# A change to a kernel

A Trainium2 kernel in raw Bass. Each change is traced through the code before it is run; then its result is given, and at the end why.

## The inputs

From the reference program:

~~~python
kernel_name = 'mk_gnn_preln_d4_gnn_r8_eb46f0'
~~~

The reference program's inputs, by name, type and shape:

~~~text
x: float32 [12500, 32]
src: int32 [400000]
dst: int32 [400000]
edge_attr_10: float32 [400000, 10]
edge_attr_3: float32 [400000, 3]
edge_attr_32: float32 [400000, 32]
edge_attr_4: float32 [400000, 4]
edge_attr_8: float32 [400000, 8]
edge_weight: float32 [400000]
L0_gnn_eps: float32 [1]
L1_gnn_W1: float32 [10, 16]
L1_gnn_W2: float32 [16, 896]
L3_gnn_fc_w1: float32 [8, 256]
L3_gnn_fc_w2: float32 [256, 256]
~~~

## The kernel

This version passes the check below. Parts that the changes do not touch are left out, as marked.

~~~python
from contextlib import ExitStack
import concourse.bass as bass
from concourse import mybir
F32 = mybir.dt.float32
BF16 = mybir.dt.bfloat16
I32 = mybir.dt.int32
ALU = mybir.AluOpType
ACT = mybir.ActivationFunctionType
AX = mybir.AxisListType
N, D, E = 12500, 32, 400000
P = 128
T = 5
GE = P * T
G = E // GE
NP, NJ = 125, N // 125
EJ = E // NP
UNROLL = 4
PEEL = G - (G - 2 * UNROLL + 3) // UNROLL * UNROLL
TRASH = P
WIN = 32
# ... lines 21 to 33 left out
EMB_ROWS = (EMB1 + EMB3) * T
SPLIT = 3
SUM1, MSG1 = 64, 96
EPS = 1e-5
TANH_GAIN = 1.593
class Group:
    def __init__(self, base, i=None):
        self.base, self.i = base, i
    def slot(self, n):
        return self.base % n
    def times(self, per, more=0):
        at = per * self.base + more
        return at if self.i is None else self.i * (per * UNROLL) + at
    def turn(self, n):
        at = self.base // n
        return at if self.i is None else self.i * (UNROLL // n) + at
def wait_count(eng, sem, count):
    if isinstance(count, int) and count <= 0:
        return
    eng.wait_ge(sem, count)
# ... lines 54 to 65 left out
class Sems:
    def __init__(self, nc, prefix):
        self.nc, self.prefix, self.made = nc, prefix, {}
# ... lines 69 to 78 left out
        sb = lambda name, shape, dt=F32: ctx.enter_context(nc.sbuf_tensor(name, shape, dt))
        zeros = sb("zeros", [P, 2 * D])
        vec = sb("vec", [NP, EJ * 3])
# ... lines 82 to 160 left out
        sb = lambda name, shape, dt=F32: ctx.enter_context(nc.sbuf_tensor(f"L{layer}_{name}", shape, dt))
# ... lines 162 to 246 left out
def edge_pass(nc, a, layer):
# ... lines 248 to 251 left out
    width = {"e32": 32, "unit": 3, "weight": 1, "e4": 4}
    emb = {1: EMB1, 3: EMB3}.get(layer)
# ... lines 254 to 257 left out
    with ExitStack() as ctx:
        sem = a["sems"][layer]
        sb = lambda name, shape, dt=F32: ctx.enter_context(nc.sbuf_tensor(f"g{layer}_{name}", shape, dt))
        ps = lambda name, shape, dt=F32: ctx.enter_context(nc.psum_tensor(f"g{layer}_{name}", shape, dt))
        idx = {n: [sb(f"i_{n}{s}", [P, T], I32) for s in range(UNROLL)] for n in ("src", "dst")}
# ... lines 263 to 266 left out
        msg = [sb(f"msg{s}", [P, T, D]) for s in range(2)] if layer != 2 else got["dst"]
# ... lines 268 to 270 left out
        earlier = sb("earlier", [P, T, P])
        idxf = sb("idxf", [P, T])
        repeat = sb("repeat", [P, T])
        before = sb("before", [P, P])
# ... lines 275 to 277 left out
        gathered = [sem(f"gathered{s}") for s in range(2)]
        scattered = [sem(f"scattered{s}") for s in range(2)]
        v, load_used, got_used, same_ready, slot_ready, msg_ready, sum_ready, summed_ready, const, const2, weights_in, weights_ready = (
# ... lines 281 to 293 left out
        if layer == 1:
            w1 = sb("w1", [EMB1, HID1])
            w2_in = sb("w2_in", [HID1, 7, MUL1, OUT1])
            w2 = sb("w2", [HID1, 1024])
            vec_w = sb("vec_w", [HID1, MUL1, OUT1])
            vec_w_ready = sem("vec_w_ready")
            ht = [sb(f"ht{s}", [HID1, GE]) for s in range(2)]
# ... lines 301 to 310 left out
            p_h = ps("p_h", [HID1, 1024])
            p_w = [ps(f"p_w{s}", [P, 1024]) for s in range(2)]
        if layer == 3:
            w1 = sb("w1", [EMB3, HID3])
            w2_in = sb("w2_in", [P, 2, 4, MUL3, MUL3])
            w2 = sb("w2", [P, 2, 256])
            ht = [sb(f"ht{s}", [P, 2, GE]) for s in range(2)]
# ... lines 318 to 320 left out
            prods = sb("prods", [P, T, 128])
# ... lines 322 to 326 left out
            p_h = [ps(f"p_h{k}", [P, 1024]) for k in range(2)]
            p_w = ps("p_w", [P, 3 * 512])
        if emb:
            h_mm, ht_ready, w_mm, w_used, red_ready, gate_ready = (
                sem(n) for n in ("h_mm", "ht_ready", "w_mm", "w_used", "red_ready", "gate_ready"))
# ... lines 332 to 358 left out
        def _(pool):
# ... lines 360 to 367 left out
            def gather(g):
# ... lines 369 to 373 left out
                for n in gathers:
                    for t in range(T):
# ... lines 376 to 378 left out
                        ).then_inc(gathered[s2], 16)
# ... lines 380 to 399 left out
            for s in range(2):
                pool.wait_ge(scattered[s], SCATTERED * ((G + 1 - s) // 2))
        @block.vector
        def _(dve):
# ... lines 404 to 430 left out
            def body(g):
# ... lines 432 to 457 left out
                dve.wait_ge(gathered[s2], g.turn(2) * GATHERED + GATHERED)
                if layer == 0:
                    link(vec.tensor_add(got["src"][s2][:], got["src"][s2][:], attr["e32"][s][:]))
                    vec.tensor_scalar_max(msg[s2][:], got["src"][s2][:], 0.0).then_inc(msg_ready, 1)
                    dve.wait_ge(msg_ready, g.times(1, 1))
# ... lines 463 to 466 left out
                if layer == 1:
# ... lines 468 to 474 left out
                    for t in range(T):
                        b = (g.base * T + t) % 2
                        dve.wait_ge(w_mm, g.times(T, t + 1))
                        vec.tensor_mul(prod[:, t, :].rearrange("p (o u) -> p o u", u=32), p_w[b][:, 0:768].rearrange("p (o u) -> p o u", u=32),
                                       spread(u32[:, t, :], [P, 24, 32], 1))
                        vec.tensor_tensor(prodv[:, t, :].rearrange("p (k w u) -> p k w u", w=8, u=16),
                                          spread(p_w[b][:, 768:896].rearrange("p (w u) -> p w u", u=16), [P, 3, 8, 16], 1),
                                          spread(v16[:, t, :, :].rearrange("p u k -> p k u"), [P, 3, 8, 16], 2), ALU.mult
                                          ).then_inc(w_used, 1)
                    dve.wait_ge(w_used, g.times(T, T))
                    vec.tensor_reduce(red[:], prod[:].rearrange("p t (o u) -> p t o u", u=32), AX.X, ALU.add).then_inc(red_ready, 1)
# ... lines 486 to 495 left out
                    vec.tensor_scalar_mul(msg[s2][:, :, 8:32], vout[:].rearrange("p t w k -> p t (w k)"), 0.25).then_inc(msg_ready, 1)
                    dve.wait_ge(msg_ready, g.times(1, 1))
                    vec.sem_inc(got_used)
                    vec.sem_inc(load_used)
                if layer == 3:
# ... lines 501 to 506 left out
                    dve.wait_ge(w_mm, g.times(1, 1))
                    pw = p_w[:, 0:1280].rearrange("p (t c) -> p t c", c=256)
# ... lines 509 to 516 left out
                    ins.then_inc(w_used, 1)
                    dve.wait_ge(w_used, g.times(1, 1))
# ... lines 519 to 524 left out
                    vec.tensor_add(msg[s2][:, :, 8:32].rearrange("p t (w k) -> p t w k", k=3), vout[:],
                                   rv[:].rearrange("p (t k) w -> p t w k", k=3)).then_inc(msg_ready, 1)
                    dve.wait_ge(msg_ready, g.times(1, 1))
# ... lines 528 to 535 left out
        def _(pe):
            def sum_repeats(g):
                s2 = g.slot(2)
                pe.wait_ge(same_ready, g.times(1, 1))
                if layer == 2:
                    pe.wait_ge(gathered[s2], g.turn(2) * GATHERED + GATHERED)
                else:
                    pe.wait_ge(msg_ready, g.times(1, 1))
# ... lines 544 to 551 left out
            def body(g):
                s, s2 = g.slot(UNROLL), g.slot(2)
                if layer == 1:
                    pe.wait_ge(loaded[s], g.turn(UNROLL) * LOADS + LOADS)
                    wait_count(pe, ht_ready, g.times(1))
# ... lines 557 to 559 left out
                    last.then_inc(h_mm, 1)
                    pe.wait_ge(ht_ready, g.times(1, 1))
                    for t in range(T):
# ... lines 563 to 565 left out
                        wait_count(pe, w_used, g.times(T, t - 1))
# ... lines 567 to 569 left out
                        last.then_inc(w_mm, 1)
                elif layer == 3:
                    pe.wait_ge(loaded[s], g.turn(UNROLL) * LOADS + LOADS)
                    wait_count(pe, ht_ready, g.times(1))
# ... lines 574 to 577 left out
                    last.then_inc(h_mm, 1)
                    if g.base >= 1:
                        sum_repeats(Group(g.base - 1, g.i))
                    pe.wait_ge(ht_ready, g.times(1, 1))
                    wait_count(pe, w_used, g.times(1))
# ... lines 583 to 586 left out
                    last.then_inc(w_mm, 1)
                else:
                    sum_repeats(g)
            if emb:
# ... lines 591 to 595 left out
            if emb:
                sum_repeats(Group(G - 1))
# ... lines 598 to 601 left out
        def _(act):
# ... lines 603 to 608 left out
            def body(g):
                s2 = g.slot(2)
                if layer == 1:
                    act.wait_ge(h_mm, g.times(1, 1))
                    wait_count(act, w_mm, g.times(T, -T))
                    nc.scalar.activation(ht[s2][:], p_h[:, 0:GE], ACT.Relu,
                                         scale=0.2 ** 0.5 / 4.0).then_inc(ht_ready, 1)
# ... lines 616 to 618 left out
                    wait_count(act, msg_ready, g.times(1, -1))
                    nc.scalar.activation(gate[s2][:], red[:, :, 0:16], ACT.Tanh, scale=1.0 / 32 ** 0.5).then_inc(gate_ready, 1)
                elif layer == 3:
                    act.wait_ge(h_mm, g.times(1, 1))
                    wait_count(act, w_mm, g.times(1, -1))
                    for k in range(2):
                        last = nc.scalar.activation(ht[s2][:, k, :], p_h[k][:, 0:GE], ACT.Relu,
                                                    scale=0.5 / 16.0 * (1.0 / 128.0) ** 0.5 / (E / N) ** 0.5)
                    last.then_inc(ht_ready, 1)
                    if g.base >= 1:
                        copy_sums(Group(g.base - 1, g.i))
                else:
                    copy_sums(g)
# ... lines 632 to 639 stand in the diff
    for step in range(WARM):
        body(plain(step))
    with eng.Fori(0, (G - WARM) // UNROLL) as i:
        for c in range(UNROLL):
            body(lambda k, c=c: Group(WARM + c - k, i))
    for step in range(G, G + DEPTH):
        body(plain(step))
assert (G - WARM) % UNROLL == 0 and WARM > DEPTH + UNROLL
def done(eng, sem, g):
    eng.wait_ge(sem, g.times(1, 1))
def free(eng, sem, g, slots):
    wait_count(eng, sem, g.times(1, 1 - slots))
# ... lines 652 to 656 left out
def window_setup(nc, a):
    with ExitStack() as ctx:
        sem = Sems(nc, "win")
        sb = lambda name, shape, dt=F32: ctx.enter_context(nc.sbuf_tensor(f"win_{name}", shape, dt))
        GP = G // NP
        dst = sb("dst", [NP, GP, GE], I32)
        row = sb("row", [NP, GP, GE], I32)
# ... lines 664 to 666 left out
        negrel = sb("negrel", [NP, GP, GE])
        rel_row = sb("rel_row", [NP, GP, GE], BF16)
        spans = sb("spans", [1, G])
# ... lines 670 to 690 left out
        def _(dve):
# ... lines 692 to 694 left out
            vec.tensor_reduce(low[:], dst[:], AX.X, ALU.min).then_inc(v, 1)
            vec.tensor_reduce(high[:], dst[:], AX.X, ALU.max).then_inc(v, 1)
# ... lines 697 to 699 left out
            vec.tensor_tensor(negrel[:], spread(low[:], [NP, GP, GE], 2), dst[:], ALU.subtract).then_inc(v, 1)
            vec.tensor_tensor(rel_row[:], row[:], spread(low[:], [NP, GP, GE], 2), ALU.subtract).then_inc(v, 1)
            dve.wait_ge(back, 32)
            vec.tensor_reduce(a["widest"][:], spans[:], AX.X, ALU.max).then_inc(widest_ready, 1)
    sem.clear()
def pair_setup(nc, a):
    CHUNKS, BLOCKS = 10, PAIRS // NP // 10
    PIECES = ((0, 2), (2, 4), (4, BLOCKS))
    GATHERED = 16 * BLOCKS
    with ExitStack() as ctx:
        sem = Sems(nc, "pair")
        sb, ps = tensors(nc, ctx, "pair")
# ... lines 712 to 788 left out
        def _(dve):
# ... lines 790 to 802 left out
            def search(c):
                dve.wait_ge(heads_in[c % 2], (c // 2 + 1) * GATHERED)
                link(vec.tensor_tensor(under[:], heads[c % 2][:], spread(node[:, blocks(c)], [NP, BLOCKS, HEADS], 2), ALU.is_lt))
                vec.tensor_reduce(place[:, blocks(c)], under[:], AX.X, ALU.add).then_inc(counted, 1)
# ... lines 807 to 811 left out
            def columns(c):
# ... lines 813 to 828 left out
                vec.scalar_tensor_tensor(row_f[s][:], inside[:], -float(OUTSIDE), row_f[s][:], ALU.mult, ALU.add).then_inc(split_ready, 1)
# ... lines 830 to 835 left out
            vec.tensor_reduce(total[:], count[:], AX.X, ALU.add).then_inc(total_ready, 1)
# ... lines 837 to 863 left out
def window_sums(nc, a, layer):
    with ExitStack() as ctx:
        sem = a["sems"][layer]
        PARTS, PJ = 4, NJ // 4
        p_all = ctx.enter_context(nc.psum_tensor(f"f{layer}_sums", [NP, NJ * D], F32)) if layer != 1 else None
# ... lines 869 to 874 left out
        rows = D if layer != 2 else 3 * D
        nodes = a["acc_t"][:, 0:N].rearrange("d (p j) -> d p j", j=NJ)
        @block.tensor
        def _(pe):
# ... lines 879 to 883 left out
            for c in range(PARTS):
                if c >= 2:
                    pe.wait_ge(taken, c - 1)
                for j in range(PJ):
                    bank, at = j // 7, j % 7 * 64
# ... lines 889 to 891 left out
            for c in range(PARTS):
                pe.wait_ge(taken, PARTS - 1 + c if c < 2 else PARTS + c - 1)
                for j in range(PJ):
                    bank, at = j // 16, j % 16 * D
# ... lines 896 to 899 left out
        def _(dve):
            vec = nc.vector
            if layer != 1:
                dve.wait_ge(turned, 1)
                vec.tensor_copy(a["sums_sb"][:], p_all[:]).then_inc(copied, 1)
# ... lines 905 to 908 left out
            for c in range(PARTS):
# ... lines 910 to 918 left out
                vec.tensor_reduce(mixed_sum[c % 2][:], mix[c % 2][:].rearrange("p j k (w u) -> p j k w u", u=8), AX.X, ALU.add).then_inc(mixed, 1)
                dve.wait_ge(mixed, c + 1)
                vec.tensor_copy(sums[:, c * PJ:(c + 1) * PJ, 8:D].rearrange("p j (w k) -> p j k w", k=3), mixed_sum[c % 2][:]).then_inc(copied, 1)
            for c in range(PARTS):
# ... lines 923 to 925 left out
                for bank in range(2):
                    j0, j1 = 16 * bank, min(16 * bank + 16, PJ)
                    own = p_part[:, c % 2, bank, 0:(j1 - j0) * D].rearrange("p (j d) -> p j d", d=D)
# ... lines 929 to 933 left out
def table_sums(nc, a, layer):
    with ExitStack() as ctx:
# ... lines 936 to 940 left out
        def _(sp):
            for t in range(T):
                sp.dma_start(parts[t][:], a["acc"][layer][t][0:N, :].rearrange("(p j) d -> p (j d)", p=NP)).then_inc(sums_in, 16)
# ... lines 944 to 949 left out
def clear_tables(nc, a, layer):
    with ExitStack() as ctx:
# ... lines 952 to 956 left out
        def _(pool):
            pool.memset(zeros[:], 0.0).then_inc(zeroed, 1)
        @block.sync
        def _(sp):
            sp.wait_ge(zeroed, 1)
            for rows in a["acc"][layer]:
                sp.dma_start(rows[0:N, :].rearrange("(p r) d -> p (r d)", p=NP), zeros[0:NP, :]).then_inc(zero_out, 16)
# ... lines 964 to 974 stand in the diff
        dist = self.dist[g.slot(2)]
        free(act, self.hot_ready, g, 2)
        for t in range(T):
# ... lines 978 to 999 stand in the diff
def window_pass_0(nc, a):
    LOADS, GATHERED = 16 * 3, 16 * T
    PIECES = ((0, 2), (2, 4), (4, 5))
# ... lines 1003 to 1009 stand in the diff
        rows = [sb(f"rows{s}", [P, T, D]) for s in range(UNROLL)]
        msg = [sb(f"msg{s}", [P, T, D]) for s in range(2)]
        pair = [sb(f"pair{s}", [P, PAIRS_G, 2]) for s in range(UNROLL)]
        hot_row = [sb(f"hot_row{s}", [P, PAIRS_G, P], BF16) for s in range(2)]
        hot_lo = [sb(f"hot_lo{s}", [P, PAIRS_G, SRC_LO], BF16) for s in range(2)]
        counts = [sb(f"counts{s}", [P, PAIRS_G, SRC_LO], BF16) for s in range(UNROLL)]
        emb = [sb(f"emb{s}", [EMB_ROWS, P]) for s in range(UNROLL)]
# ... lines 1017 to 1021 left out
        p_deg = ps("p_deg", [P, SRC_LO])
        p_count = ps("p_count", [P, 5, 512])
        p_iota = ps("p_iota", [P, P + SRC_LO])
        loaded = [sem(f"loaded{s}") for s in range(UNROLL)]
        idx_in = [sem(f"idx_in{s}") for s in range(UNROLL)]
        gathered = [sem(f"gathered{s}") for s in range(UNROLL)]
# ... lines 1028 to 1031 left out
        iota_ready, pair_hot_ready, count_mm, count_moved, added, msg_ready, zero_ready, deg_ready, deg_moved, deg_turned, deg_copied, deg_out = (
            sem(n) for n in ("iota_ready", "pair_hot_ready", "count_mm", "count_moved", "added", "msg_ready", "zero_ready",
# ... lines 1034 to 1036 left out
        def _(sp):
            def step(at):
                if g := at(0):
                    s, k = g.slot(UNROLL), g.times(1)
                    fetched(sp, gathered, g, GATHERED, UNROLL)
                    sp.nop(nofuse=True)
                    sp.dma_start(idx[s][:], pick(a["src"], k)).then_inc(idx_in[s], 16)
                    free(sp, msg_ready, g, UNROLL)
                    free(sp, w.hot_ready, g, UNROLL)
# ... lines 1046 to 1049 left out
                    sp.dma_start(emb[s][:], pick(a["emb_pack"], k)).then_inc(emb_in[s], 16)
# ... lines 1051 to 1060 left out
            for s in range(UNROLL):
                sp.wait_ge(stored[s], 32 * ((G + UNROLL - 1 - s) // UNROLL))
                sp.wait_ge(emb_out[s], 32 * ((G + UNROLL - 1 - s) // UNROLL))
# ... lines 1064 to 1076 left out
        def _(dve):
# ... lines 1078 to 1080 left out
            def step(at):
                if g := at(1):
# ... lines 1083 to 1087 left out
                    vec.tensor_copy(emb_parts[s][:, 0, :], emb[s][:]).then_inc(emb_high, 1)
# ... lines 1089 to 1092 left out
                    vec.tensor_sub(emb_rest[:], emb[s][:], emb_parts[s][:, 0, :]).then_inc(emb_left, 1)
# ... lines 1094 to 1098 left out
                    vec.tensor_add(rows[s][:], rows[s][:], edge[s][:]).then_inc(added, 1)
# ... lines 1100 to 1102 left out
                    vec.tensor_scalar_max(msg[s2][:], rows[s][:], 0.0).then_inc(msg_ready, 1)
# ... lines 1104 to 1111 left out
        def _(act):
            def step(at):
# ... lines 1114 to 1122 left out
                if g := at(2):
# ... lines 1124 to 1126 left out
                    for layer, rows in EMB.items():
                        act.dma_start(pick(a["emb_parts"][layer].rearrange("g s e n -> g s (e n)"), k).rearrange("s (r c) -> r s c", c=P),
                                      emb_parts[s][first:first + rows * T, :, :]).then_inc(emb_out[s], 16)
# ... lines 1130 to 1132 left out
        def _(pe):
# ... lines 1134 to 1150 left out
            pe.wait_ge(count_moved, len(PIECES) * G)
# ... lines 1152 to 1155 left out
def gather_tile(pool, table, idx, rows, t, sem):
    pool.indirect_dma_start(out=rows[:, t, :], out_offset=None, in_=table[0:N, :],
                            in_offset=bass.IndirectOffsetOnAxis(ap=idx[:, t:t + 1], axis=0)).then_inc(sem, 16)
def gather_rows(pool, table, idx, rows, sem):
    for t in range(T):
        gather_tile(pool, table, idx, rows, t, sem)
def load_weights_3(nc, w2_in, w2):
    vec = nc.vector
    for k in range(2):
# ... lines 1165 to 1168 left out
        vec.tensor_copy(w2[:, k, 128:192].rearrange("h (o u) -> h o u", u=8), r[2])
        last = vec.tensor_copy(w2[:, k, 192:256].rearrange("h (o u) -> h o u", u=8), r[3])
    return last
class StackedEmbedding:
    BLOCKS = ((0, 3, 0), (3, 2, 1), (5, 1, 2))
    def __init__(self, nc, a, layer, sb, columns, depth=None):
        self.nc, self.a, self.layer, sem = nc, a, layer, a["sems"][layer]
        self.rows, self.columns = EMB[layer], columns
        n = 6 * self.rows
        self.depth = depth or n
        self.emb = [sb(f"emb{s}", [self.depth, GE], BF16) for s in range(UNROLL)]
        self.whole, self.rest = sb("w1_whole", [n, columns]), sb("w1_rest", [n, columns])
        self.parts = sb("w1_parts", [n, SPLIT, columns], BF16)
        self.weights = sb("w1", [self.depth, columns], BF16)
        self.whole_in, self.split, self.placed, self.cleared = sem("w1_whole_in"), sem("w1_split"), sem("w1_placed"), sem("w1_cleared")
    def load(self, sp, g, sem):
        table = self.a["emb_parts"][self.layer]
        for first, parts, _ in self.BLOCKS:
            sp.dma_start(self.emb[g.slot(UNROLL)][first * self.rows:(first + parts) * self.rows, :],
                         table[bass.ds(g.times(1), 1), 0:parts, :, :].rearrange("g s e n -> (g s e) n")).then_inc(sem, 16)
    def load_weights(self, sp, source, shape):
        for block in range(6):
            to = self.whole[block * self.rows:(block + 1) * self.rows, :]
            sp.dma_start(to if shape is None else to.rearrange("k (u h) -> k u h", u=shape[1]), source).then_inc(self.whole_in, 16)
        sp.wait_ge(self.split, 4)
        sp.wait_ge(self.cleared, 1)
        for first, parts, part in self.BLOCKS:
            at = slice(first * self.rows, (first + parts) * self.rows)
            sp.dma_start(self.weights[at, :], self.parts[at, part, :]).then_inc(self.placed, 16)
    def split_weights(self, dve):
        vec, parts = self.nc.vector, self.parts
        for tile in self.emb:
            vec.memset(tile[:], 0.0)
        vec.memset(self.weights[:], 0.0).then_inc(self.cleared, 1)
        dve.wait_ge(self.whole_in, 6 * 16)
        vec.tensor_copy(parts[:, 0, :], self.whole[:]).then_inc(self.split, 1)
        dve.wait_ge(self.split, 1)
        vec.tensor_sub(self.rest[:], self.whole[:], parts[:, 0, :]).then_inc(self.split, 1)
        dve.wait_ge(self.split, 2)
        vec.tensor_copy(parts[:, 1, :], self.rest[:]).then_inc(self.split, 1)
        dve.wait_ge(self.split, 3)
        vec.tensor_sub(parts[:, 2, :], self.rest[:], parts[:, 1, :]).then_inc(self.split, 1)
    def ready(self, pe):
        pe.wait_ge(self.placed, 3 * 16)
def window_pass_3(nc, a):
    LOADS, GATHERED = 16 * 5, 16 * T
    BANKS = ((0, 2), (2, 4), (4, T))
# ... lines 1216 to 1231 stand in the diff
        prods = sb("prods", [P, T, 128])
# ... lines 1233 to 1240 stand in the diff
        dots_ready, x_ready, w_used, red_ready, vout_ready, msg_ready, h_mm, ht_ready, w_mm, weights_in, weights_ready = (
            sem(n) for n in ("dots_ready", "x_ready", "w_used", "red_ready", "vout_ready", "msg_ready", "h_mm", "ht_ready",
                             "w_mm", "weights_in", "weights_ready"))
        block = ctx.enter_context(nc.Block())
        @block.sync
        def _(sp):
            sp.dma_start(w2_in[:], a["w2_3"]).then_inc(weights_in, 16)
            hidden.load_weights(sp, a["w1_3"], None)
            def step(at):
                if g := at(0):
                    s, k = g.slot(UNROLL), g.times(1)
                    fetched(sp, gathered, g, GATHERED, UNROLL)
                    sp.nop(nofuse=True)
# ... lines 1254 to 1260 stand in the diff
            pipeline(sp, step)
        @block.gpsimd
        def _(pool):
            def step(at):
                if g := at(0):
                    s = g.slot(UNROLL)
                    free(pool, msg_ready, g, UNROLL)
# ... lines 1268 to 1274 stand in the diff
            vec = nc.vector
            hidden.split_weights(dve)
            dve.wait_ge(weights_in, 16)
# ... lines 1278 to 1284 stand in the diff
                    free(dve, msg_ready, g, 1)
                    v8 = gs[:, :, 8:32].rearrange("p t (u k) -> p t u k", k=3)
                    vec.tensor_mul(dots[:], v8, spread(sh[:, :, 1:4], [P, T, 8, 3], 2)).then_inc(dots_ready, 1)
                    vec.tensor_mul(x16[:, :, 0:8], gs[:, :, 0:8], sh[:, :, 0:1].to_broadcast([P, T, 8]))
                    vec.tensor_mul(sv[:].rearrange("p t k u -> p t u k"), v8, sh[:, :, 0:1].unsqueeze(3).to_broadcast([P, T, 8, 3]))
                    done(dve, dots_ready, g)
# ... lines 1291 to 1297 stand in the diff
                        vec.tensor_mul(prodt[:, t0:t1, :].rearrange("p t (w u) -> p t w u", u=8),
                                       pw[:, :, 128:192].rearrange("p t (w u) -> p t w u", u=8), spread(gs[:, t0:t1, 0:8], [P, n, 8, 8], 2))
                        for t in range(t0, t1):
                            last = vec.tensor_mul(prodv[:, 3 * t:3 * t + 3, :].rearrange("p k (w u) -> p k w u", u=9)[:, :, :, 0:8],
                                                  spread(pw[:, t - t0, 192:256].rearrange("p (w u) -> p w u", u=8), [P, 3, 8, 8], 1),
# ... lines 1303 to 1332 stand in the diff
            pipeline(act, step)
        @block.tensor
        def _(pe):
            pe.wait_ge(weights_ready, 1)
            hidden.ready(pe)
            def step(at):
# ... lines 1339 to 1360 stand in the diff
        self.nc, self.a, self.layer, sem = nc, a, layer, a["sems"][layer]
        self.rel_row = [sb(f"rel_row{s}", [SPLIT * WIN, GE], BF16) for s in range(UNROLL)]
        self.nodes = [sb(f"nodes{s}", [SPLIT * WIN, D], BF16) for s in range(UNROLL)]
        self.hot = [sb(f"hot_t{s}", [SPLIT * WIN, GE], BF16) for s in range(2)]
        self.p_rows = ps("p_rows", [P, T, D])[:] if p_rows is None else p_rows
        self.hot_ready, self.rows_ready = sem("hot_t_ready"), sem("rows_ready")
    def load(self, sp, g, sem):
        s, k = g.slot(UNROLL), g.times(1)
        sp.nop(nofuse=True)
        base = sp.value_load(self.a["base_sb"][0:1, bass.ds(k, 1)], min_val=0, max_val=N - 1)
        sp.dma_start(self.rel_row[s][:], self.a["rel_row"][bass.ds(k, 1), :].to_broadcast([SPLIT * WIN, GE])).then_inc(sem, 16)
        for part in range(SPLIT):
            sp.dma_start(self.nodes[s][part * WIN:(part + 1) * WIN, :],
                         self.a["split"][self.layer][bass.ds(base, WIN), part * D:(part + 1) * D]).then_inc(sem, 16)
    def one_hot(self, dve, g):
        free(dve, self.rows_ready, g, 2)
        self.nc.vector.tensor_scalar(self.hot[g.slot(2)][:], self.rel_row[g.slot(UNROLL)][:], self.a["node_iota"][:, 0:1], None,
                                     ALU.is_equal).then_inc(self.hot_ready, 1)
    def product(self, pe, g):
        done(pe, self.hot_ready, g)
        nodes = self.nodes[g.slot(UNROLL)]
        for t in range(T):
            last = self.nc.tensor.matmul(self.p_rows[:, t, :], self.hot[g.slot(2)][:, t * P:(t + 1) * P], nodes[:],
                                         start=True, stop=True)
        last.then_inc(self.rows_ready, 1)
def window_pass_1(nc, a):
    LOADS_A, LOADS_B, GATHERED = 16 * 7, 16 * 3, 16 * T
    SGT, G_ROWS, T_AT, QUAD, WIDE = 24, 16, 16, 32, 64
    with ExitStack() as ctx:
        sem = a["sems"][1]
# ... lines 1391 to 1397 stand in the diff
        p_src = p_wv[:].rearrange("p (t s w u) -> p s t w u", s=2, w=8, u=8)[:, 0]
        p_dst = p_wv[:].rearrange("p (t s c) -> p s t c", s=2, c=64)[:, 1]
        p_sgt = ps("p_sgt", [P, 4 * P])
        p_he = ps("p_he", [P, 1024])
        p_xt = p_he[0:SPLIT * 32, :]
        p_xe = [ps(f"p_xe{s}", [P, 512]) for s in range(2)]
        idx = [sb(f"idx{s}", [P, T], I32) for s in range(UNROLL)]
        hidden = StackedEmbedding(nc, a, 1, sb, P, P)
# ... lines 1406 to 1408 left out
        rows = [sb(f"rows{s}", [P, T, D]) for s in range(UNROLL)]
# ... lines 1410 to 1414 left out
        xt = [sb(f"xt{s}", [P, GE], BF16) for s in range(2)]
        he = [sb(f"he{s}", [P, GE]) for s in range(UNROLL)]
# ... lines 1417 to 1420 left out
        sgt = [sb(f"sgt{s}", [P, GE]) for s in range(2)]
# ... lines 1422 to 1424 left out
        msg = [sb(f"msg{s}", [P, T, MSG1]) for s in range(2)]
# ... lines 1426 to 1437 left out
        gathered = [sem(f"gathered{s}") for s in range(UNROLL)]
        (he_mm, he_ready, src_copied, dst_copied, dots_ready, q_ready, high_ready, rest_ready, mid_ready, low_ready,
         xt_mm, xt_ready, xe_ready, prod_ready, sgt_tile, wv_ready, wv_used, redv_ready, vout_ready, sgt_first, sgt_last, out_ready,
         gate_ready, gate_copied, msg_ready, weights_in, vec_w_ready, vec_w2_ready, weights_ready, picks, bent_ready, cleared, wdst_ready) = (
# ... lines 1442 to 1448 left out
        def _(sp):
# ... lines 1450 to 1453 left out
            def step(at):
                if g := at(0):
# ... lines 1456 to 1458 left out
                    sp.dma_start(idx[s][:], pick(a["src"], k)).then_inc(idx_in[s], 16)
# ... lines 1460 to 1497 left out
                        gather_tile(pool, a["table"][1], idx[s], rows[s], t, gathered[s])
            pipeline(pool, step)
        @block.vector
        def _(dve):
# ... lines 1502 to 1544 left out
            def step(at):
# ... lines 1546 to 1550 left out
                if g := at(2):
                    done(dve, dots_ready, g)
                    free(dve, low_ready, g, 2)
                    vec.tensor_reduce(x32[g.slot(2)][:, :, 16:32], dots[g.slot(2)][:], AX.X, ALU.add).then_inc(q_ready, 1)
# ... lines 1555 to 1573 left out
                if g := at(4):
# ... lines 1575 to 1577 left out
                    vec.tensor_reduce(redv[:], prodv[:].rearrange("p t (o u) -> p t o u", u=9), AX.X, ALU.add).then_inc(redv_ready, 1)
# ... lines 1579 to 1592 left out
                if g := at(4):
                    s2 = g.slot(2)
                    done(dve, wdst_ready, g)
                    vec.tensor_mul(msg[s2][:, :, 0:SUM1].rearrange("p t (w u) -> p t w u", u=8), wdst[s2][:].rearrange("p t (w u) -> p t w u", u=8),
                                   spread(gate[s2][:, :, 8:16], [P, T, 8, 8], 3)).then_inc(msg_ready, 1)
# ... lines 1598 to 1604 left out
        def _(act):
            def activate(g, t0, t1):
                act.wait_ge(sgt_tile, g.times(T, t1))
                at, n = t0 % 4 * P, (t1 - t0) * P
                nc.scalar.copy(sgt[g.slot(2)][:, t0 * P:t1 * P], p_sgt[:, at:at + n]).then_inc(sgt_last if t1 == T else sgt_first, 1)
            def step(at):
# ... lines 1611 to 1617 left out
                if g := at(1):
# ... lines 1619 to 1623 left out
                    nc.scalar.copy(v16[s][:, :, 0:8, :].rearrange("p t u k -> p t (u k)"), rows[s][:, :, 8:32]).then_inc(src_copied, 1)
                if g := at(4):
# ... lines 1626 to 1628 left out
                    nc.scalar.activation(bent[s2][:], p_out[:, :, 0:G_ROWS], ACT.Tanh, scale=1.0 / 32 ** 0.5).then_inc(bent_ready, 1)
                    done(act, gate_ready, g)
                    free(act, w.acc_ready, g, 2)
                    nc.scalar.copy(msg[s2][:, :, SUM1:SUM1 + 8], gate[s2][:, :, 0:8]).then_inc(gate_copied, 1)
# ... lines 1633 to 1636 left out
                if g := at(1):
# ... lines 1638 to 1644 left out
                    nc.scalar.activation(he[s][:], p_he[:, 0:GE], ACT.Relu, scale=0.2 ** 0.5 / 4.0).then_inc(he_ready, 1)
# ... lines 1646 to 1652 left out
                if g := at(2):
                    done(act, xt_mm, g)
                    wait_count(act, xe_ready, g.times(T, -T))
                    nc.scalar.copy(xt[g.slot(2)][0:SPLIT * 32, :], p_xt[:, 0:GE]).then_inc(xt_ready, 1)
# ... lines 1657 to 1745 left out
def dense_pass_2(nc, a):
    QUARTERS, SLOTS, BANKS = 4, 8, 8
    HI_Q = SRC_HI // QUARTERS
    WIDTH = HI_Q * SRC_LO
    BANK = WIDTH // BANKS
    CHUNKS = (N + P - 1) // P
    with ExitStack() as ctx:
        sem = a["sems"][2]
        sb, ps = tensors(nc, ctx, "d2")
        nodes = sb("nodes", [P, CHUNKS, 3 * D], BF16)
        rows = [sb(f"rows{s}", [P, WIDTH], BF16) for s in range(SLOTS)]
# ... lines 1757 to 1837 left out
        for layer in range(4):
# ... lines 1839 to 1884 left out
~~~

## The check

Each version is built for the chip and then run in the instruction-level simulator with its race detector on. The run must end, and the outputs must be finite and agree with the reference within bounds. A version can fail by a data race, a semaphore race, a deadlock, NaN or inf, wrong values, a read of memory that it has not written, or a refusal by the build. The simulator fills memory that was never written with NaN and refuses most reads of bytes that still belong to an earlier tile. The race detector takes semaphore waits and drains, with what follows from them, as order. Queue order serves between TensorE's matmuls and transposes, except in the row-tile case below; on another engine it does not order a compute instruction's write after an earlier compute instruction's read, whatever the distance. It also counts as data races, when nothing orders them, two engines on one PSUM bank and 32-partition quadrant, reads included; two matmuls from different row tiles of one tiling mode into one bank and quadrant; and two Pool instructions in which different Q7 cores both read or both write the same 16 partitions, the cores being counted from each operand's start partition. A wait on an engine's compute instruction covers its earlier compute instructions. Most reads of SBUF or PSUM bytes last written under another tensor's name are refused, padding included.

## Change 1, to the kernel above

~~~diff
--- before.py
+++ after.py
@@ -632,8 +632,8 @@
             groups(act, body)
             if emb:
                 copy_sums(Group(G - 1))
-DEPTH = 4
-WARM = (G - DEPTH - UNROLL) % UNROLL + DEPTH + UNROLL
+DEPTH = 5
+WARM = (G - DEPTH - UNROLL - 1) % UNROLL + DEPTH + UNROLL + 1
 def pipeline(eng, body):
     def plain(step):
         return lambda k: Group(step - k) if 0 <= step - k < G else None
@@ -964,11 +964,12 @@
                 sp.dma_start(rows[N:N + TRASH, :], zeros[0:TRASH, 0:D]).then_inc(zero_out, 16)
             sp.wait_ge(zero_out, 32 * T)
 class WindowPass:
-    def __init__(self, nc, a, layer, sb, ps, p_acc=None, width=D):
+    def __init__(self, nc, a, layer, sb, p_accs, width=D, hots=2):
         self.nc, self.a, self.width, sem = nc, a, width, a["sems"][layer]
+        self.hots, self.accs = hots, len(p_accs)
         self.dist = [sb(f"dist{s}", [P, T, WIN]) for s in range(2)]
-        self.hot = [sb(f"hot{s}", [P, T, WIN]) for s in range(2)]
-        self.p_acc = ps("p_acc", [D, WIN])[:] if p_acc is None else p_acc
+        self.hot = [sb(f"hot{s}", [P, T, WIN]) for s in range(hots)]
+        self.p_accs = p_accs
         self.dist_ready, self.hot_ready, self.acc_ready, self.acc_added = (
             sem(n) for n in ("dist_ready", "hot_ready", "acc_ready", "acc_added"))
     def one_hot(self, act, g, negrel):
@@ -978,22 +979,23 @@
             last = self.nc.scalar.activation(dist[:, t, :], self.a["row_iota"][:, 0:WIN], ACT.Abs, bias=negrel[:, t:t + 1])
         last.then_inc(self.dist_ready, 1)
         done(act, self.dist_ready, g)
-        free(act, self.acc_ready, g, 2)
-        self.nc.scalar.activation(self.hot[g.slot(2)][:], dist[:], ACT.Relu, scale=-1.0, bias=1.0).then_inc(self.hot_ready, 1)
+        free(act, self.acc_ready, g, self.hots)
+        self.nc.scalar.activation(self.hot[g.slot(self.hots)][:], dist[:], ACT.Relu, scale=-1.0, bias=1.0).then_inc(self.hot_ready, 1)
     def sum_window(self, pe, g, msg, msg_ready):
         done(pe, self.hot_ready, g)
         done(pe, msg_ready, g)
-        free(pe, self.acc_added, g, 1)
+        free(pe, self.acc_added, g, self.accs)
         pe.nop(nofuse=True)
         for t in range(T):
-            last = self.nc.tensor.matmul(self.p_acc, msg[:, t, :], self.hot[g.slot(2)][:, t, :], start=t == 0, stop=t == T - 1)
+            last = self.nc.tensor.matmul(self.p_accs[g.slot(self.accs)], msg[:, t, :], self.hot[g.slot(self.hots)][:, t, :],
+                                         start=t == 0, stop=t == T - 1)
         last.then_inc(self.acc_ready, 1)
     def add_window(self, dve, g):
         base = dve.value_load(self.a["base_sb"][0:1, bass.ds(g.times(1), 1)], min_val=0, max_val=N - 1)
         done(dve, self.acc_ready, g)
         free(dve, self.acc_added, g, 1)
         nodes = self.a["acc_t"][0:self.width, bass.ds(base, WIN)]
-        self.nc.vector.tensor_add(nodes, nodes, self.p_acc).then_inc(self.acc_added, 1)
+        self.nc.vector.tensor_add(nodes, nodes, self.p_accs[g.slot(self.accs)]).then_inc(self.acc_added, 1)
 def tensors(nc, ctx, prefix):
     return (lambda name, shape, dt=F32: ctx.enter_context(nc.sbuf_tensor(f"{prefix}_{name}", shape, dt)),
             lambda name, shape, dt=F32: ctx.enter_context(nc.psum_tensor(f"{prefix}_{name}", shape, dt)))
@@ -1003,7 +1005,7 @@
     with ExitStack() as ctx:
         sem = a["sems"][0]
         sb, ps = tensors(nc, ctx, "w0")
-        w = WindowPass(nc, a, 0, sb, ps)
+        w = WindowPass(nc, a, 0, sb, [ps("p_acc", [D, WIN])[:]])
         idx = [sb(f"idx{s}", [P, T], I32) for s in range(UNROLL)]
         edge = [sb(f"edge{s}", [P, T, D]) for s in range(UNROLL)]
         negrel = [sb(f"negrel{s}", [P, T]) for s in range(UNROLL)]
@@ -1216,16 +1218,19 @@
     with ExitStack() as ctx:
         sem = a["sems"][3]
         sb, ps = tensors(nc, ctx, "w3")
-        w = WindowPass(nc, a, 3, sb, ps)
+        p_all = ps("p_all", [P, 8 * 512])
+        p_h = [p_all[:, 2 * P * t0:2 * P * t1].rearrange("p (k e) -> p k e", k=2) for t0, t1 in BANKS]
+        p_w = [p_all[:, (6 + T * s) * 256:(6 + T * s + T) * 256] for s in range(2)]
+        w = WindowPass(nc, a, 3, sb, [p_all[0:D, T * 256 + WIN * s:T * 256 + WIN * (s + 1)] for s in range(2)], hots=UNROLL)
         idx = [sb(f"idx{s}", [P, T], I32) for s in range(UNROLL)]
         harm = [sb(f"harm{s}", [P, T, 4]) for s in range(UNROLL)]
         hidden = StackedEmbedding(nc, a, 3, sb, HID3)
         negrel = [sb(f"negrel{s}", [P, T]) for s in range(UNROLL)]
         rows = [sb(f"rows{s}", [P, T, D]) for s in range(UNROLL)]
-        msg = [sb(f"msg{s}", [P, T, D]) for s in range(2)]
+        msg = [sb(f"msg{s}", [P, T, D]) for s in range(UNROLL)]
         w2_in = sb("w2_in", [P, 2, 4, MUL3, MUL3])
         w2 = sb("w2", [P, 2, 256])
-        ht = [sb(f"ht{s}", [P, 2, GE]) for s in range(2)]
+        ht = [sb(f"ht{s}", [P, 2, GE]) for s in range(UNROLL)]
         x16 = sb("x16", [P, T, 16])
         sv = sb("sv", [P, T, 3, MUL3])
         dots = sb("dots", [P, T, MUL3, 3])
@@ -1233,8 +1238,6 @@
         prodt = sb("prodt", [P, T, 64])
         prodv = sb("prodv", [P, T * 3, 8 * 9])
         rt = sb("rt", [P, T, 8])
-        p_h = [ps(f"p_h{k}", [P, 1024]) for k in range(2)]
-        p_w = ps("p_w", [P, 3 * 512])
         loaded = [sem(f"loaded{s}") for s in range(UNROLL)]
         idx_in = [sem(f"idx_in{s}") for s in range(UNROLL)]
         gathered = [sem(f"gathered{s}") for s in range(UNROLL)]
@@ -1254,7 +1257,6 @@
                     sp.dma_start(idx[s][:], pick(a["src"], k)).then_inc(idx_in[s], 16)
                     free(sp, msg_ready, g, UNROLL)
                     free(sp, w.hot_ready, g, UNROLL)
-                    free(sp, h_mm, g, UNROLL)
                     sp.dma_start(harm[s][:].rearrange("p t d -> p (t d)"), pick(a["e4"], k)).then_inc(loaded[s], 16)
                     hidden.load(sp, g, loaded[s])
                     sp.dma_start(negrel[s][:], pick(a["negrel"], k)).then_inc(loaded[s], 16)
@@ -1268,7 +1270,16 @@
                     pool.nop(nofuse=True)
                     arrived(pool, idx_in, g, 16)
                     pool.nop(nofuse=True)
-                    gather_rows(pool, a["table"][3], idx[s], rows[s], gathered[s])
+                    wait_count(pool, msg_ready, g.times(1, -2))
+                    pool.nop(nofuse=True)
+                    gather_tile(pool, a["table"][3], idx[s], rows[s], 0, gathered[s])
+                    wait_count(pool, x_ready, g.times(1, -1))
+                    pool.nop(nofuse=True)
+                    gather_tile(pool, a["table"][3], idx[s], rows[s], 1, gathered[s])
+                    for b in range(len(BANKS)):
+                        wait_count(pool, w_used, g.times(len(BANKS), b + 1 - 2 * len(BANKS)))
+                        pool.nop(nofuse=True)
+                        gather_tile(pool, a["table"][3], idx[s], rows[s], 2 + b, gathered[s])
             pipeline(pool, step)
         @block.vector
         def _(dve):
@@ -1278,7 +1289,7 @@
             load_weights_3(nc, w2_in, w2).then_inc(weights_ready, 1)
             def step(at):
                 if g := at(2):
-                    s2 = g.slot(2)
+                    sm = g.slot(UNROLL)
                     gs, sh = rows[g.slot(UNROLL)], harm[g.slot(UNROLL)]
                     arrived(dve, loaded, g, LOADS)
                     arrived(dve, gathered, g, GATHERED)
@@ -1291,7 +1302,7 @@
                     vec.tensor_reduce(x16[:, :, 8:16], dots[:], AX.X, ALU.add).then_inc(x_ready, 1)
                     done(dve, x_ready, g)
                     for b, (t0, t1) in enumerate(BANKS):
-                        n, pw = t1 - t0, p_w[:, t0 * 256:t1 * 256].rearrange("p (t c) -> p t c", c=256)
+                        n, pw = t1 - t0, p_w[g.slot(2)][:, t0 * 256:t1 * 256].rearrange("p (t c) -> p t c", c=256)
                         dve.wait_ge(w_mm, g.times(len(BANKS), b + 1))
                         vec.tensor_mul(prods[:, t0:t1, :].rearrange("p t (w u) -> p t w u", u=16),
                                        pw[:, :, 0:128].rearrange("p t (w u) -> p t w u", u=16), spread(x16[:, t0:t1, :], [P, n, 8, 16], 2))
@@ -1303,30 +1314,28 @@
                                                   spread(sv[:, t, :, :], [P, 3, 8, 8], 2))
                         last.then_inc(w_used, 1)
                     dve.wait_ge(w_used, g.times(len(BANKS), len(BANKS)))
-                    free(dve, w.acc_ready, g, 2)
+                    free(dve, w.acc_ready, g, UNROLL)
                     vec.tensor_reduce(rt[:], prodt[:].rearrange("p t (w u) -> p t w u", u=8), AX.X, ALU.add).then_inc(red_ready, 1)
-                    vec.tensor_reduce(msg[s2][:, :, 0:8], prods[:].rearrange("p t (w u) -> p t w u", u=16), AX.X, ALU.add)
+                    vec.tensor_reduce(msg[sm][:, :, 0:8], prods[:].rearrange("p t (w u) -> p t w u", u=16), AX.X, ALU.add)
                     done(dve, red_ready, g)
                     vec.tensor_mul(prodv[:].rearrange("p (t k) (w u) -> p t w k u", k=3, u=9)[:, :, :, :, 8], spread(rt[:], [P, T, 8, 3], 3),
                                    spread(sh[:, :, 1:4], [P, T, 8, 3], 2)).then_inc(vout_ready, 1)
-                if g := at(3):
+                if g := at(5):
                     w.add_window(dve, g)
                 if g := at(2):
                     done(dve, vout_ready, g)
-                    vec.tensor_reduce(msg[g.slot(2)][:, :, 8:32].rearrange("p t (w k) -> p t k w", k=3),
+                    vec.tensor_reduce(msg[g.slot(UNROLL)][:, :, 8:32].rearrange("p t (w k) -> p t k w", k=3),
                                       prodv[:].rearrange("p (t k) (w u) -> p t k w u", k=3, u=9), AX.X, ALU.add).then_inc(msg_ready, 1)
             pipeline(dve, step)
         @block.scalar
         def _(act):
             def step(at):
                 if g := at(1):
-                    s2 = g.slot(2)
-                    done(act, h_mm, g)
-                    wait_count(act, w_mm, g.times(len(BANKS), -len(BANKS)))
-                    for k in range(2):
-                        last = nc.scalar.activation(ht[s2][:, k, :], p_h[k][:, 0:GE], ACT.Relu,
-                                                    scale=0.5 / 16.0 * (1.0 / 128.0) ** 0.5 / (E / N) ** 0.5)
-                    last.then_inc(ht_ready, 1)
+                    wait_count(act, w_mm, g.times(len(BANKS), len(BANKS) * (1 - UNROLL)))
+                    for b, (t0, t1) in enumerate(BANKS):
+                        act.wait_ge(h_mm, g.times(len(BANKS), b + 1))
+                        nc.scalar.activation(ht[g.slot(UNROLL)][:, :, t0 * P:t1 * P], p_h[b], ACT.Relu,
+                                             scale=0.5 / 16.0 * (1.0 / 128.0) ** 0.5 / (E / N) ** 0.5).then_inc(ht_ready, 1)
                 if g := at(2):
                     arrived(act, loaded, g, LOADS)
                     w.one_hot(act, g, negrel[g.slot(UNROLL)])
@@ -1339,22 +1348,23 @@
                 if g := at(1):
                     s = g.slot(UNROLL)
                     arrived(pe, loaded, g, LOADS)
-                    free(pe, ht_ready, g, 1)
-                    for k in range(2):
-                        for c0, c1 in ((0, 512), (512, GE)):
-                            last = nc.tensor.matmul(p_h[k][:, c0:c1], hidden.weights[:, k * P:(k + 1) * P], hidden.emb[s][:, c0:c1], start=True, stop=True)
-                    last.then_inc(h_mm, 1)
+                    for b, (t0, t1) in enumerate(BANKS):
+                        wait_count(pe, ht_ready, g.times(len(BANKS), b + 1 - len(BANKS)))
+                        for k in range(2):
+                            last = nc.tensor.matmul(p_h[b][:, k, :], hidden.weights[:, k * P:(k + 1) * P], hidden.emb[s][:, t0 * P:t1 * P],
+                                                    start=True, stop=True)
+                        last.then_inc(h_mm, 1)
                 if g := at(2):
-                    done(pe, ht_ready, g)
                     for bank, (t0, t1) in enumerate(BANKS):
-                        wait_count(pe, w_used, g.times(len(BANKS), bank + 1 - len(BANKS)))
+                        pe.wait_ge(ht_ready, g.times(len(BANKS), bank + 1))
+                        wait_count(pe, w_used, g.times(len(BANKS), bank + 1 - 2 * len(BANKS)))
                         for t in range(t0, t1):
                             for k in range(2):
-                                last = nc.tensor.matmul(p_w[:, t * 256:(t + 1) * 256], ht[g.slot(2)][:, k, t * P:(t + 1) * P], w2[:, k, :],
+                                last = nc.tensor.matmul(p_w[g.slot(2)][:, t * 256:(t + 1) * 256], ht[g.slot(UNROLL)][:, k, t * P:(t + 1) * P], w2[:, k, :],
                                                         start=k == 0, stop=k == 1)
                         last.then_inc(w_mm, 1)
-                if g := at(3):
-                    w.sum_window(pe, g, msg[g.slot(2)], msg_ready)
+                if g := at(4):
+                    w.sum_window(pe, g, msg[g.slot(UNROLL)], msg_ready)
             pipeline(pe, step)
 class WindowGather:
     def __init__(self, nc, a, layer, sb, ps, p_rows=None):
@@ -1391,7 +1401,7 @@
         sb, ps = tensors(nc, ctx, "w1")
         p_low = ps("p_low", [P, 512])
         p_rows = p_low[:, 0:T * D].rearrange("p (t d) -> p t d", d=D)
-        w = WindowPass(nc, a, 1, sb, ps, p_low[0:MSG1, T * D:T * D + WIN], MSG1)
+        w = WindowPass(nc, a, 1, sb, [p_low[0:MSG1, T * D:T * D + WIN]], MSG1)
         p_out = p_low[:, T * D + WIN:T * (D + WIDE) + WIN].rearrange("p (t o) -> p t o", o=WIDE)
         wg = WindowGather(nc, a, 1, sb, ps, p_rows)
         p_wv = ps("p_wv", [P, T * P])
~~~

### Trace

1. Hunks in order.
- `DEPTH` 4→5, `WARM` formula; affects every `pipeline` user.
- `WindowPass`: `hot` gets `hots` slots, `p_accs` becomes a list, waits on `acc_ready` and `acc_added` use `hots`/`accs`.
- Passes 0 and 1: a one-element `p_accs`, `hots=2`.
- Pass 3 PSUM: one `p_all` [128, 4096] fp32 holds `p_h`, two `p_w`, two accumulators; `msg`, `ht`, `hot` get 4 slots.
- SP: `free(sp, h_mm, g, UNROLL)` removed.
- Pool: gathers paced by `msg_ready`, `x_ready`, `w_used`.
- DVE: `p_w[g.slot(2)]`, `msg[sm]`, `add_window` at stage 5.
- ACT: `h_mm` and `ht_ready` now count 3 per group.
- PE: stage 1 per bank, stage 2 double-buffered, `sum_window` at stage 4.

2. `WARM`. G = 400000/640 = 625. New: (625−5−4−1)%4 + 10 = 3+10 = 13; (625−13)%4 = 612%4 = 0 and 13 > 9, so the assert holds. The old formula gives 617%4+8 = 9, against a need of > 8, consistent. In the loop the smallest base is 13−5 = 8, so waits such as `g.times(3, -9)` stay positive. Passes 0 and 1 keep their old waits (`hots=2`, `accs=1`).

3. PSUM map, 512 fp32 columns per bank. `p_h[0]` = 0:512 (bank 0), `p_h[1]` = 512:1024 (bank 1), `p_h[2]` = 1024:1280 (bank 2, first half). Accumulators: 1280:1312 and 1312:1344, partitions 0–31, so bank 2, quadrant 0. `p_w[0]` = 1536:2816: t0,t1 in bank 3, t2,t3 in bank 4, t4 = 2560:2816 in bank 5. `p_w[1]` = 2816:4096: t0 = 2816:3072 in bank 5, t1,t2 in bank 6, t3,t4 in bank 7. The total is 16 KiB, exactly PSUM; the old `p_h`, `p_w` and `p_acc` allocations are gone. Each matmul output is at most 256 columns, aligned to 256, so it stays in one bank. Banks 2, 5, 6 and 7 are shared between pieces that different engines touch.

4. Rule in use. The Trainium skill, "PSUM — Partial Sum Buffer", states that two engines on one bank and quadrant collide even on disjoint columns and even read against read, so guards must go by bank and quadrant. The check counts such unordered pairs as data races.

5. Bank 6, group 1 (slot 1), step 3. PE, bank index 0: waits `ht_ready >= 4`; `w_used` count 3+1−6 = −2, skipped; writes t0 (bank 5), t1 (bank 6); `w_mm` becomes 4. DVE: `dve.wait_ge(w_mm, g.times(len(BANKS), b + 1))` = 4, then reads `pw` t0:t1, banks 5 and 6, all 128 partitions. PE, bank index 1: waits `ht_ready >= 5`; `w_used` count 3+2−6 = −1, skipped; writes t2 at 3328:3584, bank 6. Does anything order that write against DVE's read of t1 at 3072:3328? DVE waited only for `w_mm` 4, which precedes the t2 matmuls. PE waited only on ACT's `ht_ready`, and ACT's fifth increment depends on `h_mm >= 5`, not on DVE. The pair is unordered: TensorE write and VectorE read on bank 6, all four quadrants. The same holds for t3 (read at `w_mm` 5) against t4 (written next) in bank 7. In a middle trip, g = 101, PE's wait is `w_used >= 303+2−6 = 299`, group 99 only, so it recurs on every odd group up to 623.

6. Bank 5. Group 0: DVE reads t4 of `p_w[0]` after `w_mm >= 3`. PE then writes t0 of `p_w[1]` for group 1 with the `w_used` wait skipped (−2). Between them PE runs stage 1 of group 2, waiting `ht_ready >= 4..6`, again ACT only. This pair is unordered too, and arises slightly before step 5's.

7. Bank 2, quadrant 0. ACT reads `p_h[2]` of group g after `h_mm >= 3g+3`. PE step 4 runs stage 1 of group 3, stage 2 of group 2 (waits `ht_ready` up to 9, group 2's last activation), then `sum_window` of group 0 writing 1280:1312. ACT's read of `p_h[2]` for group 3 raises `ht_ready` to 12, which PE has not awaited. `done(pe, self.hot_ready, g)` for group 0 covers ACT's step 2 only. So PE's accumulation and ACT's read meet unordered in bank 2. DVE's `add_window` read there also has no order against ACT. Written-bits alone are safe: PE finishes each start…stop group before the next `start=True` in its own program order.

8. Removed `free(sp, h_mm, g, UNROLL)`. SP overwrites `hidden.emb[s]`, last read by PE stage 1 of group g−4. `free(sp, msg_ready, g, UNROLL)` waits `msg_ready >= g−3`; DVE raised it after waiting `w_mm >= 3(g−4)+3`, and a wait on an engine's compute instruction covers its earlier compute instructions, including those stage-1 matmuls. Closed by that chain.

9. Pool pacing. For group g: `msg_ready >= g−2` is group g−3's message; `x_ready >= g−1` is group g−2; `w_used >= 3g+b−5` is group g−2, bank b. DVE's work on group g−2 needs `gathered` of g−2 and PE stage 2 of g−2, none of which needs group g's gather. PE stage 2 of g−2 follows stage 1 of g−1, needing `loaded` of g−1; SP's waits for that reach back to g−5. No cycle. `gathered[s]` still gains 5×16 = 80 = `GATHERED`. The body of `arrived` is left out.

10. ACT and PE counts. `ht[g%4]` write waits `w_mm >= 3g−9`, the end of stage 2 of group g−4: correct. PE's rewrite of `p_h[b]` waits `ht_ready >= 3g+b−2`, bank b of g−1: correct by address. `p_w` rewrite waits `w_used >= 3g+b−5`, piece b of g−2: correct by address, not by bank.

11. Accumulator and slots. PE `free(pe, acc_added, g, 2)` waits `acc_added >= g−1`, group g−2, which DVE adds at step g+3, needing `acc_ready >= g−1` from PE step g+2. DVE's `free(dve, w.acc_ready, g, UNROLL)` needs group g−4's sum from PE step g, before DVE step g+2. The last group, 624, adds at step 629, inside `range(G, G + DEPTH)`. These close without deadlock. `hot[g%4]` is guarded likewise with `self.hots`. SBUF growth is mainly two more `ht` tiles of 5,120 bytes per partition; the total cannot be formed.

12. Weighing. The build has legal operands and a PSUM that fits exactly; counts admit no deadlock. The faults are unordered two-engine accesses to one bank and quadrant: bank 5 (first at groups 0/1), banks 6 and 7 (each odd group), bank 2 (ACT, PE, DVE). They lack an ordering on every schedule and appear in the first trips of `window_pass_3`, provided that pass is run; its call is in left-out lines. The forecast is a data race, reported as a PSUM bank conflict.

Verdict before the run: it fails with a data race (chance of passing: 4 in 100).

### Result

The version failed with a data race.

~~~text
PsumBankConflict: PSUM bank conflict (core 0): DVE READ(w3_p_all) and the earlier PE WRITE(w3_p_all) both use PSUM bank 5, partitions 0-31, and nothing orders them: the earlier instruction is PE instruction #61170 and engine DVE is only synchronized with PE instructions through #61162.
Prior Instruction I-20660 :  PE Matmult out=[dt.float32@w3_p_all_set+2816:[[4096, 128], [1, 256]]] in=[dt.float32@w3_w2_set+256:[[512, 128], [1, 256]], dt.float32@w3_ht1_set+640:[[1280, 128], [1, 128]]] start_tensor_calc=False stop_tensor_calc=True tile_size=(128, 128) tile_position=(0, 0) 
Current Instruction I-19409 : DVE TensorTensor wait:S[edge3_w_mm]>=3 out=[dt.float32@w3_prods_set+512:[[640, 128], [1, 128]]] in=[dt.float32@w3_p_all_set+2560:[[4096, 128], [1, 128]], dt.float32@w3_x16_set+64:[[80, 128], [16, 1], [0, 8], [1, 16]]] op=AluOpType.mult 
~~~

## Trying a fix

Step 6 found this fault: the DVE read at 2560 waits `w_mm` 3, reaching PE #61162; the PE write at 2816, #61170, shares bank 5. Steps 5 and 7 name its siblings. Pieces need banks of their own, and what still shares a bank needs waits.

~~~diff
--- before.py
+++ after.py
@@ -1220,7 +1220,7 @@
         sb, ps = tensors(nc, ctx, "w3")
         p_all = ps("p_all", [P, 8 * 512])
-        p_h = [p_all[:, 2 * P * t0:2 * P * t1].rearrange("p (k e) -> p k e", k=2) for t0, t1 in BANKS]
-        p_w = [p_all[:, (6 + T * s) * 256:(6 + T * s + T) * 256] for s in range(2)]
-        w = WindowPass(nc, a, 3, sb, [p_all[0:D, T * 256 + WIN * s:T * 256 + WIN * (s + 1)] for s in range(2)], hots=UNROLL)
+        p_h = [p_all[:, b % 2 * 512:b % 2 * 512 + 2 * P * (t1 - t0)].rearrange("p (k e) -> p k e", k=2) for b, (t0, t1) in enumerate(BANKS)]
+        p_w = [p_all[:, (2 + 3 * s) * 512:(2 + 3 * s) * 512 + T * 256] for s in range(2)]
+        w = WindowPass(nc, a, 3, sb, [p_all[0:D, (7 - 3 * s) * 512 + 256:(7 - 3 * s) * 512 + 256 + WIN] for s in range(2)], hots=UNROLL)
         idx = [sb(f"idx{s}", [P, T], I32) for s in range(UNROLL)]
         harm = [sb(f"harm{s}", [P, T, 4]) for s in range(UNROLL)]
@@ -1350,5 +1350,5 @@
                     arrived(pe, loaded, g, LOADS)
                     for b, (t0, t1) in enumerate(BANKS):
-                        wait_count(pe, ht_ready, g.times(len(BANKS), b + 1 - len(BANKS)))
+                        wait_count(pe, ht_ready, g.times(len(BANKS), b // 2))
                         for k in range(2):
                             last = nc.tensor.matmul(p_h[b][:, k, :], hidden.weights[:, k * P:(k + 1) * P], hidden.emb[s][:, t0 * P:t1 * P],
@@ -1365,4 +1365,6 @@
                         last.then_inc(w_mm, 1)
                 if g := at(4):
+                    if g.base < 2:
+                        pe.wait_ge(w_used, g.times(len(BANKS), 2 * len(BANKS)))
                     w.sum_window(pe, g, msg[g.slot(UNROLL)], msg_ready)
             pipeline(pe, step)
~~~

`p_h` takes banks 0 and 1, its third piece reusing bank 0 behind `ht_ready`. Each `p_w` slot starts a bank; its t4 shares bank 4 or 7 with the other parity's accumulator. `acc_added` orders those sums after DVE's reads; the `w_used` wait covers groups 0 and 1. The new PE waits depend only on work issued earlier, so deadlock is unlikely. The remaining risk is a race elsewhere in the change that the first conflict hid. Chance of passing: 83 in 100.

The patched version passed the check.

The run confirms that the new bank map and waits remove the reported pair and let the check finish; the patched version was not run on a chip. The patch cures the fault and keeps two `p_w` slots and two accumulators. It gives up the third `p_h` piece's own columns: PE now waits for ACT's read of the same group's first piece. No run tested the layout, `ht_ready` or startup `w_used` hunk alone.

## Why change 1 failed

The Trainium skill, "PSUM — Partial Sum Buffer", gives the rule: two engines on one bank and quadrant collide even on disjoint columns. Where the two overlap in time, a chip raises `PSUM_COLLISION` and reads return wrong data (not run on a chip). In the original, each piece of the single `p_w` had a bank to itself, and `w_used` guarded that bank together with the bytes.

The trace in hindsight. Step 6 decided it, correctly placed ahead of step 5's pair, and step 3's bank map supplied the columns. One detail of step 3 is false: not every matmul output is aligned to 256 columns, since `p_h[2]` with k = 1 starts at 1152 and the second accumulator at 1312. Each still stays inside bank 2, so the conclusion that no output crosses a bank holds. The result settles step 12's doubt: `window_pass_3` is run. The conflicts of steps 5 and 7 are not shown by any run; the patched version removes both layouts. It keeps the removal of SP's `h_mm` wait and the Pool pacing, which supports steps 8 and 9 in the simulator. Step 9 rested on the left-out body of `arrived`; step 11 left the SBUF total unformed, and the build accepted it.

To carry over. When PSUM buffers can share a bank, as when several are carved from one tensor, map each slice and each separately signalled piece to its 512-column fp32 bank and quadrant. Then check that semaphore waits or drains order every two engines sharing a bank and quadrant, not just those sharing an address.
